# A change to a kernel

A Trainium2 kernel in Tile for eight cores. Each change is traced through the code before it is run; then its result is given, and at the end why.

## The inputs

From the reference program:

~~~python
kernel_name = 'mk_decoder_preln_d1_seqx_r8_ea71b9'
~~~

The reference program's inputs, by name, type and shape, before any split over the cores:

~~~text
x: bfloat16 [16, 128, 256]
fside_S2_0: bfloat16 [128]
ctx_2048: bfloat16 [16, 128, 256]
L0_attn_Wq: bfloat16 [256, 256]
L0_attn_bq: bfloat16 [256]
L0_attn_Wk: bfloat16 [256, 256]
L0_attn_bk: bfloat16 [256]
L0_attn_Wv: bfloat16 [256, 256]
L0_attn_bv: bfloat16 [256]
L0_attn_Wo: bfloat16 [256, 256]
L0_attn_bo: bfloat16 [256]
L0_xattn_k: bfloat16 [16, 256]
L0_ffn_gate_w: bfloat16 [16, 256]
L0_ffn_expert_gate_up: bfloat16 [16, 352, 256]
L0_ffn_expert_down: bfloat16 [16, 256, 176]
L0_ffn_shared_gate_up: bfloat16 [1408, 256]
L0_ffn_shared_down: bfloat16 [256, 704]
L0_ffn_shared_gate_vec: bfloat16 [1, 256]
~~~

## The kernel

This version passes the check below.

~~~python
import contextlib
import numpy as np
import ml_dtypes
import concourse.bass as bass
import concourse.tile as tile
from concourse import mybir
BF = mybir.dt.bfloat16
F32 = mybir.dt.float32
ALU = mybir.AluOpType
ACT = mybir.ActivationFunctionType
AX = mybir.AxisListType
P = 128
NEG = -1.0e30
NCH = 28
def input_shard_spec():
    return {
        "x": (("core_a", "core_b", "hbm"), None, None),
        "ctx_2048": (("core_a", "core_b", "hbm"), None, None),
        "L0_ffn_expert_gate_up": (("core_a", "core_b", "hbm"), None, None),
        "L0_ffn_expert_down": (None, ("core_a", "core_b", "hbm"), None),
        "L0_ffn_shared_gate_up": (("core_a", "core_b", "hbm"), None),
        "L0_ffn_shared_down": (("core_a", "core_b", "hbm"), None),
    }
def _consts():
    bf = ml_dtypes.bfloat16
    d = {}
    e = np.arange(P)
    theta = 10000.0 ** (-(2.0 * ((e % 16) // 2)) / 16.0)
    ang = theta[:, None] * np.arange(P)[None, :]
    cos, sin = np.cos(ang), np.sin(ang)
    sgn = np.where(e % 2 == 0, -1.0, 1.0)[:, None]
    hm = (e[:, None] // 16 == np.arange(8)[None, :]) * 0.25
    d["rope"] = np.concatenate([cos, sgn * sin, hm], axis=1).astype(np.float32)
    ident = np.eye(P)
    mask = np.where(e[None, :] > e[:, None], NEG, 0.0)
    blk = (e[:, None] // 8 == e[None, :] // 8).astype(np.float32)
    row0 = np.zeros((P, P))
    row0[0] = 1.0
    es = np.zeros((P, P))
    es[e // 8, e] = 1.0
    d["bfc"] = np.concatenate([ident, mask, row0, blk, ident[::-1], es], axis=1).astype(bf)
    return d
def kernel(tc: tile.TileContext, ins: dict, outs: list) -> None:
    nc = tc.nc
    V, S, G, T = nc.vector, nc.scalar, nc.gpsimd, nc.tensor
    SP = nc.sync
    out = outs[0]
    C = _consts()
    cd = {k: nc.inline_tensor(v, name="cst_" + k) for k, v in C.items()}
    with contextlib.ExitStack() as st:
        cp = st.enter_context(tc.sbuf_pool(name="const", bufs=1))
        wk = st.enter_context(tc.sbuf_pool(name="work", bufs=2))
        def ct(shape, dt, name):
            return cp.tile(shape, dt, name=name)
        bW = ct([P, 6, 256], BF, "bW")
        V.memset(bW[:, 0:2, :], 0.0)
        wz = ct([P, 512], BF, "wz")
        V.memset(wz[:], 0.0)
        warm = ct([P, 1], F32, "warm")
        V.memset(warm[:], 0.0)
        nhalf = ct([P, 1], F32, "nhalf")
        V.memset(nhalf[:], -0.5)
        S.activation(warm[:], warm[:], ACT.Exp)
        x_sb = ct([P, 2, 256], BF, "x_sb")
        Wqk = ct([P, 4, 2, 256], BF, "Wqk")
        bfc = ct([P, 768], BF, "bfc")
        Wvo = ct([P, 2, 2, 256], BF, "Wvo")
        rope = ct([P, 264], F32, "rope")
        gun = ct([88, 10, 256], BF, "gun")
        dnn = ct([32, 16 * 176 + 768], BF, "dnn")
        V.memset(dnn[:, 2816 + 704 :], 0.0)
        def wload(name):
            return ins["L0_attn_W" + name][:, :].rearrange("(k p) e -> p k e", p=P)
        SP.dma_start(out=x_sb[:, 0, :], in_=ins["x"][0, :, :])
        SP.dma_start(out=Wqk[:, 0], in_=wload("q"))
        SP.dma_start(out=bfc[:], in_=cd["bfc"][:, :])
        SP.dma_start(out=Wqk[:, 1], in_=wload("k"))
        SP.dma_start(out=rope[:], in_=cd["rope"][:, :])
        SP.dma_start(out=x_sb[:, 1, :], in_=ins["x"][1, :, :])
        SP.dma_start(out=gun[:, 2:10], in_=ins["L0_ffn_expert_gate_up"][:, :, :].rearrange("e (q p) h -> p (e q) h", p=88))
        SP.dma_start(out=gun[:, 0:2], in_=ins["L0_ffn_shared_gate_up"][:, :].rearrange("(q p) h -> p q h", p=88))
        SP.dma_start(out=dnn[:, 0:2816].rearrange("p (e i) -> p e i", e=16), in_=ins["L0_ffn_expert_down"][:, :, :].rearrange("e h i -> h e i"))
        SP.dma_start(out=dnn[:, 2816 : 2816 + 704], in_=ins["L0_ffn_shared_down"][:, :])
        SP.dma_start(out=Wvo[:, 0], in_=wload("v"))
        c_sb = ct([P, 2, 256], BF, "c_sb")
        SP.dma_start(out=c_sb[:], in_=ins["ctx_2048"][:, :, :].rearrange("b s e -> s b e"))
        SP.dma_start(out=Wvo[:, 1], in_=wload("o"))
        kpad = nc.dram_tensor("kpad", [16, 384], BF)
        kst = ct([16, 384], BF, "kst")
        toep = ct([P, 16, 256], BF, "toep")
        skip = ct([P, 1], BF, "skip")
        gwn = ct([P, 256], BF, "gwn")
        V.memset(kst[:, 256:384], 0.0)
        V.memset(gwn[:], 0.0)
        mygu = ct([P, 4 * 352], BF, "mygu")
        mysg = ct([P, 2 * 176], BF, "mysg")
        mywd = ct([P, NCH * 32], BF, "mywd")
        egT = ct([P, 4, 8, 352], BF, "egT")
        sgT = ct([P, 2, 1472], BF, "sgT")
        wdT = ct([P, 8, NCH, 32], BF, "wdT")
        V.memset(sgT[:, :, 1408:1472], 0.0)
        ident, maskn, row0, blk, flip = (bfc[:, i * P : (i + 1) * P] for i in range(5))
        esel = bfc[:, 640:768]
        hm = rope[:, 256:264]
        tabs = [rope[:, 0:P], rope[:, P : 2 * P]]
        mask4 = maskn.unsqueeze(1).broadcast_to([P, 4, P])
        ident4 = ident.unsqueeze(1).broadcast_to([P, 4, P])
        bd = ct([P, P], BF, "bd")
        mpad = [ct([P, P], BF, f"mpad{b}") for b in range(2)]
        cwpad = [ct([P, P], BF, f"cwpad{b}") for b in range(2)]
        vaug = [ct([P, 16, 17], BF, f"vaug{b}") for b in range(2)]
        for b in range(2):
            V.memset(mpad[b][:], 0.0)
            V.memset(cwpad[b][:], 0.0)
            V.memset(vaug[b][:], 1.0)
        cT = ct([P, 2, 2, P], BF, "cT")
        cTr = ct([P, 2, 2, P], BF, "cTr")
        cE = ct([P, 2, 2, 16, 8, 8], BF, "cE")
        gwT = ct([P, 2, 17], BF, "gwT")
        x1 = ct([P, 2, 256], F32, "x1")
        x2 = ct([P, 2, 256], F32, "x2")
        ob = [ct([P, 256], BF, f"ob{b}") for b in range(2)]
        every = [ct([P, 8, 256], BF, f"every{b}") for b in range(2)]
        kin = ct([16, 256], BF, "kin")
        ps = st.enter_context(tc.psum_pool(name="ps", bufs=1, reuse_waits="tile"))
        st.enter_context(tc.manual_schedule())
        def pst(shape, dt, tag):
            return ps.tile(shape, dt, name=tag, tag=tag, bufs={"s0": 3, "s1": 2, "pt": 2, "o": 1}[tag])
        def wt(shape, dt, tag, bufs=1):
            return wk.tile(shape, dt, name=tag, tag=tag, bufs=bufs)
        class Batch:
            def __init__(self, b):
                self.b = b
                self.s = f"s{b}"
            def wt(self, shape, dt, tag, bufs=1):
                return wt(shape, dt, f"{tag}_{self.b}", bufs)
            def ln_a(self, src, parts=(0, 1, 2)):
                if 0 in parts:
                    self.src = src
                    self.st6 = self.wt([P, 6], F32, "st6", 2)
                    V.bn_stats(self.st6[:], src)
                if 1 in parts:
                    self.mv = self.wt([P, 2], F32, "mv", 2)
                    V.bn_aggr(self.mv[:], self.st6[:])
                if 2 in parts:
                    ve = self.wt([P, 1], F32, "ve", 2)
                    V.tensor_scalar(ve[:], self.mv[:, 1:2], 1e-5, None, ALU.add)
                    self.rs = self.wt([P, 1], F32, "rs", 2)
                    G.tensor_tensor(self.rs[:], ve[:], nhalf[:], ALU.pow)
            def ln_b(self):
                self.xn = self.wt([P, 256], BF, "xn", 2)
                V.tensor_scalar(self.xn[:], self.src, self.mv[:, 0:1], self.rs[:, 0:1], ALU.subtract, ALU.mult)
            def flip2(self, src, copy=S.copy):
                tp = pst([P, 2, P], BF, "pt")
                for k in range(2):
                    T.transpose(tp[:, k, :], src[:, k * P : (k + 1) * P], ident)
                dst = self.wt([P, 2, P], BF, "tT", 2)
                copy(dst[:], tp[:])
                return dst
            def xnT(self, copy=S.copy):
                self.xT = self.flip2(self.xn, copy)
            def proj(self, rot, fs=(0, 1)):
                if fs[0] == 0:
                    self.pd = pst([P, 4, P], F32, self.s)
                dst = self.pd
                for f in fs:
                    for c in range(2):
                        cs = slice(c * P, (c + 1) * P)
                        o = dst[:, f * 2 + c, :]
                        for k in range(2):
                            T.matmul(o, lhsT=Wqk[:, rot * 2 + f, k, cs], rhs=self.xT[:, k, :], start=(k == 0), stop=False)
                        T.matmul(o, lhsT=bW[:, rot * 2 + f, cs], rhs=row0, start=False, stop=True)
                if rot:
                    self.pr = dst
                else:
                    self.pq = dst
            def projv(self):
                self.pv = pst([P, 256], F32, "pt")
                for k in range(2):
                    T.matmul(self.pv[:], lhsT=self.xT[:, k, :], rhs=Wvo[:, 0, k, :], start=(k == 0), stop=False)
                T.matmul(self.pv[:], lhsT=row0, rhs=bW[:, 4, :], start=False, stop=True)
            def rope1(self):
                self.t1 = self.wt([P, 4, P], BF, "t1")
                V.tensor_tensor(self.t1[:], self.pq[:], tabs[0].unsqueeze(1).broadcast_to([P, 4, P]), ALU.mult)
            def rope2(self, part):
                if part == 0:
                    self.t2 = self.wt([P, 4, P], BF, "t2")
                    V.tensor_tensor(self.t2[:], self.pr[:], tabs[1].unsqueeze(1).broadcast_to([P, 4, P]), ALU.mult)
                else:
                    self.qk = self.wt([P, 2, 2, P], BF, "qk")
                    V.tensor_tensor(
                        self.qk[:].rearrange("p f c s -> p (f c s)"),
                        self.t1[:].rearrange("p f s -> p (f s)"),
                        self.t2[:].rearrange("p f s -> p (f s)"),
                        ALU.add,
                    )
                    self.qbd = self.wt([P, 2, 8, P], BF, "qbd")
            def vcopy(self):
                S.copy(vaug[self.b][:, :, 0:16], self.pv[:].rearrange("p (h d) -> p h d", h=16))
            def heads(self, on_act, on_pool=(), which=range(8)):
                for h in which:
                    if h in on_act:
                        S.activation(self.qbd[:, :, h, :], self.qk[:, 0, :, :], ACT.Copy, scale=hm[:, h : h + 1])
                    else:
                        (G if h in on_pool else V).tensor_scalar(self.qbd[:, :, h, :], self.qk[:, 0, :, :], hm[:, h : h + 1], None, ALU.mult)
            def score(self, g, parts=(0, 1)):
                self.sas = getattr(self, "sas", {})
                if 0 in parts:
                    self.sas[g] = pst([P, 4, P], F32, self.s)
                    T.matmul(self.sas[g][:], lhsT=ident, rhs=mask4, start=True, stop=False)
                if 1 in parts:
                    for j in range(4):
                        h = g * 4 + j
                        T.matmul(self.sas[g][:, j, :], lhsT=self.qbd[:, h // 8, h % 8, :], rhs=self.qk[:, 1, h // 8, :], start=False, stop=(j == 3))
            def rowmax(self, g):
                V.tensor_reduce(mpad[self.b][:, g * 4 : g * 4 + 4], self.sas[g][:], AX.X, ALU.max, negate=True)
            def maxT(self):
                mps = pst([P, P], BF, "pt")
                T.transpose(mps[:], mpad[self.b][:], ident)
                self.mT = self.wt([P, P], BF, "mT")
                S.copy(self.mT[:], mps[:])
            def scoreT(self, g, parts=(0, 1)):
                self.sbs = getattr(self, "sbs", {})
                if 0 in parts:
                    self.sbs[g] = sb = pst([P, 4, P], F32, self.s if g < 2 else "s0")
                    c = g // 2
                    T.matmul(sb[:], lhsT=self.qk[:, 1, c, :], rhs=self.qbd[:, c, (g % 2) * 4 : (g % 2) * 4 + 4, :], start=True, stop=False)
                    if g == 3:
                        T.matmul(sb[:], lhsT=maskn, rhs=ident4, start=False, stop=False)
                if 1 in parts:
                    for j in range(4):
                        h = g * 4 + j
                        T.matmul(self.sbs[g][:, j, :], lhsT=ident[:, h : h + 1].broadcast_to([P, P]), rhs=self.mT[:], start=False, stop=(j == 3))
            def expo(self, g):
                ee = self.wt([P, 4, P], BF, "ee", 4)
                S.activation(ee[:], self.sbs[g][:], ACT.Exp)
                self.lastee = ee
                if g != 3:
                    em = self.wt([P, 4, P], BF, "em", 4)
                    G.affine_select(em[:], ee[:], [[0, 4], [1, P]], ALU.is_ge, 0.0, base=0, channel_multiplier=-1)
                    ee = em
                self.sbs[g] = ee
            def av(self, g):
                if g == 0:
                    self.o = pst([P, 16, 17], F32, "o")
                for j in range(4):
                    h = g * 4 + j
                    T.matmul(self.o[:, h, :], lhsT=self.sbs[g][:, j, :], rhs=vaug[self.b][:, h, :], start=True, stop=True)
            def norm(self):
                r = self.wt([P, 16, 1], F32, "r")
                V.reciprocal(r[:], self.o[:, :, 16:17])
                self.on = self.wt([P, 256], BF, "on")
                V.tensor_tensor(self.on[:].rearrange("p (h d) -> p h d", h=16), self.o[:, :, 0:16], r[:].broadcast_to([P, 16, 16]), ALU.mult)
            def onT(self, copy=S.copy):
                self.oT = self.flip2(self.on, copy)
            def wo(self):
                self.y = pst([P, 256], F32, "pt")
                for k in range(2):
                    T.matmul(self.y[:], lhsT=self.oT[:, k, :], rhs=Wvo[:, 1, k, :], start=(k == 0), stop=False)
                T.matmul(self.y[:], lhsT=row0, rhs=bW[:, 5, :], start=False, stop=True)
            def addx(self):
                V.tensor_tensor(x1[:, self.b, :], self.y[:], x_sb[:, self.b, :], ALU.add)
            def skipcv(self):
                self.cv = self.wt([P, 256], BF, "cv")
                G.tensor_tensor(self.cv[:], self.xn[:], c_sb[:, self.b, :], ALU.mult)
            def skipmm(self):
                self.hk = pst([P, 256], F32, "pt")
                T.matmul(self.hk[:], lhsT=bd[:], rhs=self.cv[:], start=True, stop=True)
            def skipadd(self):
                self.sk = self.wt([P, 256], F32, "sk")
                hs = self.wt([P, 256], F32, "hs")
                S.copy(hs[:], self.hk[:])
                G.tensor_tensor(self.sk[:], hs[:], c_sb[:, self.b, :], ALU.mult)
                G.tensor_tensor(self.sk[:], self.sk[:], x1[:, self.b, :], ALU.add)
            def kvmul(self, l, hh, eng=V):
                if l == hh == 0:
                    self.kv = self.wt([P, 2, 16, 8, 8], BF, "kv")
                    self.z = self.wt([P, 2, 16, 8, 8], BF, "z")
                    self.vT = self.xT[:].rearrange("p l (h i) -> p l h i", h=16)
                hs = slice(hh * 8, hh * 8 + 8)
                eng.tensor_tensor(self.kv[:, l, hs], self.vT[:, l, hs].unsqueeze(2).broadcast_to([P, 8, 8, 8]), cE[:, self.b, l, hs], ALU.mult)
            def conv(self, l, hh):
                yp = pst([P, 8, 8, 8], F32, self.s)
                kv = self.kv
                for h8 in range(8):
                    h = hh * 8 + h8
                    if l == 0:
                        T.matmul(yp[:, h8], lhsT=toep[:, h, P:256], rhs=kv[:, 0, h], start=True, stop=True)
                    else:
                        T.matmul(yp[:, h8], lhsT=toep[:, h, 0:P], rhs=kv[:, 0, h], start=True, stop=False)
                        T.matmul(yp[:, h8], lhsT=toep[:, h, P:256], rhs=kv[:, 1, h], start=False, stop=True)
                self.yps = getattr(self, "yps", {})
                self.yps[l, hh] = yp
            def evac(self, l, hh):
                ysb = self.wt([P, 8, 8, 8], BF, "ysb", 2)
                S.copy(ysb[:], self.yps[l, hh][:])
                self.yps[l, hh] = ysb
            def gate(self, l, hh):
                hs = slice(hh * 8, hh * 8 + 8)
                cTv = cTr[:, self.b, l, :].rearrange("p (h i) -> p h i", h=16)
                V.tensor_tensor(self.z[:, l, hs], self.yps[l, hh][:], cTv[:, hs].unsqueeze(2).broadcast_to([P, 8, 8, 8]), ALU.mult)
            def back(self, l):
                if l == 0:
                    self.hy = pst([P, 256], F32, self.s)
                for i in range(8):
                    T.matmul(
                        self.hy[:, l * P : (l + 1) * P],
                        lhsT=self.z[:, l, :, :, i].rearrange("p h j -> p (h j)"),
                        rhs=flip,
                        start=(i == 0),
                        stop=(i == 7),
                    )
            def addh(self):
                V.tensor_tensor(x2[:, self.b, :], self.sk[:], self.hy[:], ALU.add)
            def logits(self):
                rp = pst([P, 17], F32, "pt")
                for k in range(2):
                    T.matmul(rp[:], lhsT=self.xT[:, k, :], rhs=gwT[:, k, :], start=(k == 0), stop=(k == 1))
                self.rp = rp
            def top4(self):
                rp = self.rp
                m8 = self.wt([P, 8], F32, "m8")
                V.max(m8[:], rp[:, 0:16])
                nm = self.wt([P, 1], F32, "nm")
                V.tensor_scalar(nm[:], m8[:, 0:1], -0.5, None, ALU.mult)
                self.th = th = self.wt([P, 17], F32, "th")
                S.activation(th[:, 0:16], rp[:, 0:16], ACT.Tanh, bias=nm[:, 0:1], scale=0.5)
                S.activation(th[:, 16:17], rp[:, 16:17], ACT.Tanh, scale=0.5)
                self.m8 = m8
            def top(self):
                self.tk = self.wt([P, 16], F32, "top")
                V.tensor_scalar(self.tk[:], self.rp[:, 0:16], self.m8[:, 3:4], None, ALU.is_ge)
            def weigh(self, step):
                th = self.th
                if step == 0:
                    self.den = self.wt([P, 16], F32, "den")
                    V.tensor_scalar(self.den[:], th[:, 0:16], -1.0, 1.0, ALU.mult, ALU.add)
                elif step == 1:
                    V.reciprocal(self.den[:], self.den[:])
                elif step == 2:
                    V.tensor_tensor(self.den[:], self.den[:], self.tk[:], ALU.mult)
                elif step == 3:
                    self.ex = self.wt([P, 16], F32, "ex")
                    self.ssum = self.wt([P, 1], F32, "ssum")
                    V.scalar_tensor_tensor(self.ex[:], th[:, 0:16], 1.0, self.den[:], ALU.add, ALU.mult, accum_out=self.ssum[:])
                    self.sg = self.wt([P, 1], F32, "sg")
                    V.tensor_scalar(self.sg[:], th[:, 16:17], 0.5, 0.5, ALU.mult, ALU.add)
                elif step == 4:
                    V.reciprocal(self.ssum[:], self.ssum[:])
                else:
                    V.tensor_scalar(cwpad[self.b][:, 0:16], self.ex[:], self.ssum[:, 0:1], None, ALU.mult)
            def cwt(self):
                cps = pst([P, P], BF, "s1" if self.b else "pt")
                T.transpose(cps[:], cwpad[self.b][:], ident)
                self.cwT = self.wt([P, P], BF, "cwT")
                V.tensor_copy(self.cwT[:], cps[:])
            def cwb(self):
                cwps = pst([P, P], F32, "pt")
                T.matmul(cwps[:], lhsT=esel, rhs=self.cwT[:], start=True, stop=True)
                self.cwB = self.wt([P, P], BF, "cwB")
                V.tensor_copy(self.cwB[:], cwps[:])
            def gateup(self, it, halves=False):
                gu = pst([P, 2, 2, P], F32, "s1" if (it % 5 in (1, 3) if self.b else it in (3, 4)) else "s0")
                for g, j in ((0, 0), (1, 0), (0, 1), (1, 1)):
                    ch = it * 2 + j
                    for k in range(2):
                        if ch < 6:
                            w = sgT[:, k, g * 704 + ch * P : g * 704 + (ch + 1) * P]
                        else:
                            w = egf[:, k * 2 + g, bass.ds(ch - 6, P, step=22)]
                        T.matmul(gu[:, g, j, :], lhsT=w, rhs=self.xT[:, k, :], start=(k == 0), stop=(k == 1))
                s_ = self.wt([P, 2, P], BF, "s_", 6)
                for js in (slice(0, 1), slice(1, 2)) if halves else (slice(0, 2),):
                    S.activation(s_[:, js], gu[:, 0, js], ACT.Silu)
                self.gus = getattr(self, "gus", {})
                self.gus[it] = (s_, gu)
            def act(self, it, halves=False):
                s_, gu = self.gus[it]
                a_ = self.wt([P, 2, P], BF, "a_", 8)
                for js in (slice(0, 1), slice(1, 2)) if halves else (slice(0, 2),):
                    V.tensor_tensor(a_[:, js], s_[:, js], gu[:, 1, js], ALU.mult)
                self.gus[it] = a_
            def cwmul(self, it, eng=V):
                if it >= 3:
                    h_ = self.wt([P, 2, P], BF, "h_", 6)
                    eng.tensor_tensor(h_[:], self.gus[it][:], self.cwB[:].unsqueeze(1).broadcast_to([P, 2, P]), ALU.mult)
                    self.gus[it] = h_
            def down(self, it):
                if not hasattr(self, "acc"):
                    self.acc = pst([P, 2, 256], F32, "o")
                    self.accs = self.acc[:, 0, :] if self.b == 0 else pst([P, 256], F32, "pt")[:]
                for j in range(2):
                    ch = it * 2 + j
                    T.matmul(self.acc[:, 1, :] if it >= 3 else self.accs, lhsT=self.gus[it][:, j, :], rhs=wdT[:, :, ch, :], start=ch in (0, 6), stop=ch in (5, NCH - 1))
            def partial(self):
                self.fx = self.wt([P, 256], F32, "fx")
                if self.b == 0:
                    S.activation(self.fx[:], self.accs, ACT.Copy, scale=self.sg[:, 0:1])
                    G.tensor_tensor(self.fx[:], self.fx[:], x2[:, self.b, :], ALU.add)
                else:
                    V.tensor_tensor(self.fx[:], self.acc[:, 1, :], x2[:, self.b, :], ALU.add)
            def final(self):
                if self.b == 0:
                    V.tensor_tensor(ob[self.b][:], self.acc[:, 1, :], self.fx[:], ALU.add)
                else:
                    V.scalar_tensor_tensor(ob[self.b][:], self.accs, self.sg[:, 0:1], self.fx[:], ALU.mult, ALU.add)
            def send(self):
                b = self.b
                parts = (slice(0, P),) if b == 0 else (slice(0, 48), slice(48, 88), slice(88, P))
                with tc.collective(replica_groups=[list(range(8))], shared_outs=[every[b][:]], sems=len(parts)) as cc_:
                    for ps_, recv in zip(parts, cc_.sems):
                        cc_.remote_dma_broadcast_einops(every[b][ps_], ob[b][ps_], remote_sem=recv, repeat="R p f -> S p R f")
                    for ps_, recv in zip(parts, cc_.sems):
                        cc_.wait_inc(recv, 16, acquire=[every[b][ps_]])
                for ps_ in parts:
                    SP.dma_start(out=out[:, :, :].rearrange("(r b) s e -> b s r e", b=2)[b, ps_], in_=every[b][ps_])
        egf = egT[:].rearrange("p kg r x -> p kg (r x)")
        wtiles = {}
        def weights_pe():
            wp = pst([P, 8, P], BF, "s0")
            wq = pst([P, 8, P], BF, "s0")
            wtiles["gu"] = [t[:].rearrange("p a b -> p (a b)") for t in (wp, wq)]
            for k in range(2):
                for g in range(2):
                    for e in range(2):
                        for q in range(2):
                            n = g * 4 + e * 2 + q
                            T.transpose(wtiles["gu"][k][:, n * 88 : n * 88 + 88], gun[:, 2 + e * 4 + g * 2 + q, k * P : (k + 1) * P], ident[0:88, 0:88])
            wtiles["sg"] = ws = pst([P, 2, 2, 88], BF, "pt")
            for k in range(2):
                for q in range(2):
                    T.transpose(ws[:, k, q, :], gun[:, q, k * P : (k + 1) * P], ident[0:88, 0:88])
        def weights_pe2(cs):
            if cs[0] == 0:
                wtiles["wd"] = pst([P, NCH, 32], BF, "s0")
            wd = wtiles["wd"]
            for c in cs:
                src = dnn[:, 2816 + c * P : 2816 + (c + 1) * P] if c < 6 else dnn[:, bass.ds(c - 6, P, step=22)]
                T.transpose(wd[:, c, :], src, ident[0:32, 0:32])
        def weights_copy(which):
            if which < 2:
                S.copy(mygu[:, which * 704 : (which + 1) * 704], wtiles["gu"][which][:, 0:704])
            else:
                S.copy(mysg[:], wtiles["sg"][:].rearrange("p k q r -> p (k q r)"))
        def weights_copy2():
            S.copy(mywd[:], wtiles["wd"][:].rearrange("p c h -> p (c h)"))
        sending = tc.collective(replica_groups=[list(range(8))], shared_outs=[egT[:], sgT[:], wdT[:]], sems=3)
        def weights_send(which):
            if which == 0:
                wtiles["cc"] = sending.__enter__()
            cc_ = wtiles["cc"]
            a, b, c = cc_.sems
            if which == 0:
                cc_.remote_dma_broadcast_einops(
                    sgT[:, :, 0:1408].rearrange("p k (r x) -> p k r x", r=8), mysg[:].rearrange("p (k x) -> p k x", k=2), remote_sem=a, repeat="R p k x -> S p k R x"
                )
            elif which == 1:
                cc_.remote_dma_broadcast_einops(egT[:], mygu[:].rearrange("p (g x) -> p g x", g=4), remote_sem=b, repeat="R p g x -> S p g R x")
            else:
                cc_.remote_dma_broadcast_einops(wdT[:].rearrange("p r c h -> p r (c h)"), mywd[:], remote_sem=c, repeat="R p x -> S p R x")
                cc_.wait_inc(a, 16, acquire=[sgT[:]])
                cc_.wait_inc(b, 16, acquire=[egT[:]])
                cc_.wait_inc(c, 16, acquire=[wdT[:]])
                sending.__exit__(None, None, None)
        def swap_w(f):
            w0, w1 = (Wqk[:, f2].rearrange("p k (i two) -> p k i two", two=2) for f2 in (f, f + 2))
            for t_ in range(2):
                V.tensor_copy(w1[:, :, :, t_], w0[:, :, :, 1 - t_])
        def swap_b():
            bv = bW[0:1].rearrange("p f (i two) -> p f i two", two=2)
            for t_ in range(2):
                S.copy(bv[:, 2:4, :, t_], bv[:, 0:2, :, 1 - t_])
        def toeplitz():
            G.tensor_copy(kst[:, 0:256], kin[:, ::-1])
            SP.dma_start(out=kpad[:, :], in_=kst[:])
            SP.dma_start(out=skip[:], in_=ins["fside_S2_0"][:].unsqueeze(1))
            SP.dma_start(out=gwn[0:16, :], in_=ins["L0_ffn_gate_w"][:, :])
            SP.dma_start(out=gwn[16:17, :], in_=ins["L0_ffn_shared_gate_vec"][:, :])
            SP.dma_start(out=toep[:], in_=bass.AP(tensor=kpad[:, :].tensor, offset=0, ap=[[1, P], [384, 16], [1, 256]]))
        cts = {}
        def ctx1(b):
            cts[b] = tp = pst([P, 2, P], BF, "s0" if b else "pt")
            for k in range(2):
                T.transpose(tp[:, k, :], c_sb[:, b, k * P : (k + 1) * P], ident)
            S.copy(cT[:, b, :, :], tp[:])
        PE, COPY = 0, 1
        def ctx2(b, part):
            if part == PE:
                cts[b] = tr = pst([P, 2, P], F32, "pt")
                T.matmul(tr[:], lhsT=flip, rhs=cT[:, b, :, :], start=True, stop=True)
            else:
                S.copy(cTr[:, b, :, :], cts[b][:])
        def ctx3(b, l):
            cTv = cT[:, b, :, :].rearrange("p l (h j) -> p l h j", h=16)
            G.tensor_copy(cE[:, b, l, :, :, :], cTv[:, l, :, :].unsqueeze(3).broadcast_to([P, 16, 8, 8]))
        def rest(part):
            if part == PE:
                cts["gw"] = tp = pst([P, 2, P], BF, "s0")
                for k in range(2):
                    T.transpose(tp[:, k, :], gwn[:, k * P : (k + 1) * P], ident)
            else:
                V.tensor_scalar(bd[:], blk, skip[:, 0:1], None, ALU.mult)
                S.copy(gwT[:], cts["gw"][:, :, 0:17])
        A, B = Batch(0), Batch(1)
        def filler(n):
            fps = pst([P, 512], F32, "s0")
            for _ in range(n):
                T.matmul(fps[:], lhsT=wz[:, 0:P], rhs=wz[:], start=True, stop=True)
        filler(8)
        for f, name in ((0, "q"), (1, "k")):
            G.dma_start(out=bW[0:1, f, :], in_=ins["L0_attn_b" + name][:].unsqueeze(0))
        V.memset(bW[:, 4:6, :], 0.0)
        V.memset(bW[:, 2:4, :], 0.0)
        A.ln_a(x_sb[:, 0, :])
        G.dma_start(out=kin[:], in_=ins["L0_xattn_k"][:, :])
        swap_w(0)
        A.ln_b()
        A.xnT()
        swap_b()
        B.ln_a(x_sb[:, 1, :])
        swap_w(1)
        for f, name in ((4, "v"), (5, "o")):
            G.dma_start(out=bW[0:1, f, :], in_=ins["L0_attn_b" + name][:].unsqueeze(0))
        B.ln_b()
        A.proj(0)
        A.proj(1)
        B.xnT()
        A.rope1()
        A.rope2(0)
        A.rope2(1)
        toeplitz()
        B.proj(0)
        A.heads((1, 4, 6), (7,))
        A.score(0, (0,))
        A.score(2, (0,))
        A.score(1, (0,))
        A.score(0, (1,))
        A.score(2, (1,))
        A.rowmax(0)
        B.proj(1)
        A.score(1, (1,))
        A.rowmax(2)
        A.score(3)
        A.rowmax(1)
        A.projv()
        A.vcopy()
        A.scoreT(0, (0,))
        A.rowmax(3)
        A.scoreT(1, (0,))
        A.maxT()
        A.scoreT(2, (0,))
        A.scoreT(0, (1,))
        A.expo(0)
        B.rope1()
        A.scoreT(1, (1,))
        A.expo(1)
        B.rope2(0)
        A.scoreT(2, (1,))
        A.expo(2)
        B.rope2(1)
        A.scoreT(3)
        A.expo(3)
        B.heads(())
        weights_pe()
        ctx1(0)
        for g in range(4):
            A.av(g)
        weights_copy(2)
        weights_send(0)
        weights_copy(0)
        ctx3(0, 0)
        ctx2(0, PE)
        B.score(0)
        A.norm()
        B.rowmax(0)
        A.onT()
        weights_copy(1)
        weights_send(1)
        B.score(1)
        weights_pe2(range(0, 8))
        ctx2(0, COPY)
        B.rowmax(1)
        ctx3(0, 1)
        A.wo()
        ctx1(1)
        ctx2(1, PE)
        ctx2(1, COPY)
        B.score(2)
        A.addx()
        A.ln_a(x1[:, 0, :])
        weights_pe2(range(8, 28))
        weights_copy2()
        B.score(3)
        rest(PE)
        B.rowmax(2)
        A.ln_b()
        rest(COPY)
        A.xnT()
        filler(2)
        B.rowmax(3)
        A.skipcv()
        A.skipmm()
        B.maxT()
        weights_send(2)
        A.kvmul(0, 0)
        A.kvmul(0, 1)
        A.conv(0, 0)
        A.kvmul(1, 0)
        A.conv(0, 1)
        A.skipadd()
        A.evac(0, 1)
        A.kvmul(1, 1)
        A.conv(1, 0)
        A.gate(0, 0)
        A.evac(1, 0)
        A.conv(1, 1)
        B.scoreT(0)
        B.expo(0)
        A.gate(0, 1)
        A.gate(1, 0)
        B.scoreT(1)
        B.expo(1)
        A.back(0)
        A.gate(1, 1)
        A.back(1)
        A.addh()
        A.ln_a(x2[:, 0, :])
        B.scoreT(2)
        B.expo(2)
        B.scoreT(3)
        B.projv()
        B.expo(3)
        B.vcopy()
        S.activation(warm[:], B.lastee[:, 3, 0:1], ACT.Silu)
        ctx3(1, 0)
        filler(3)
        A.ln_b()
        A.xnT(V.tensor_copy)
        for g in range(4):
            B.av(g)
        filler(1)
        B.norm()
        ctx3(1, 1)
        A.logits()
        A.gateup(0)
        B.onT()
        A.top4()
        A.gateup(1)
        B.wo()
        A.gateup(2)
        A.act(0)
        A.top()
        A.weigh(0)
        A.weigh(1)
        A.act(1)
        B.addx()
        B.ln_a(x1[:, 1, :], (0,))
        A.gateup(3)
        A.weigh(2)
        B.ln_a(None, (1,))
        A.down(0)
        A.weigh(3)
        B.ln_a(None, (2,))
        A.gateup(4)
        A.weigh(4)
        A.act(2)
        A.weigh(5)
        A.gateup(5)
        A.down(1)
        B.ln_b()
        A.cwt()
        A.gateup(6)
        B.xnT()
        A.act(3)
        A.act(4)
        A.act(5)
        A.cwb()
        A.gateup(7)
        B.kvmul(0, 0)
        B.kvmul(1, 1, G)
        B.skipcv()
        A.act(6)
        B.kvmul(0, 1)
        A.cwmul(3)
        B.kvmul(1, 0)
        pe = {
            6: [lambda: B.conv(0, 0), lambda: B.conv(0, 1)],
            7: [lambda: B.conv(1, 0), B.skipmm, lambda: B.conv(1, 1)],
            8: [lambda: B.back(0)],
            12: [B.xnT],
        }
        dve = {
            6: [lambda: B.evac(0, 0), lambda: B.evac(0, 1)],
            7: [lambda: B.gate(0, 0), lambda: B.evac(1, 0), lambda: B.gate(0, 1), B.skipadd, lambda: B.evac(1, 1)],
            8: [lambda: B.gate(1, 0), lambda: B.gate(1, 1), lambda: B.back(1)],
            10: [B.addh, lambda: B.ln_a(x2[:, 1, :])],
            11: [B.ln_b],
        }
        for it in range(6, 14):
            if it > 7:
                A.act(it - 1)
            if it < 12:
                A.gateup(it + 2)
            A.down(it - 4)
            for f in pe.get(it, ()):
                f()
            A.cwmul(it - 2, G if it in (7, 9, 11, 13) else V)
            if it == 8:
                A.partial()
            for f in dve.get(it, ()):
                f()
        A.down(10)
        B.logits()
        B.top4()
        A.act(13)
        A.cwmul(12)
        B.gateup(0)
        B.top()
        B.weigh(0)
        A.down(11)
        B.gateup(1)
        B.weigh(1)
        A.cwmul(13)
        B.weigh(2)
        A.down(12)
        B.gateup(3)
        B.act(0)
        B.weigh(3)
        A.down(13)
        B.gateup(4)
        B.weigh(4)
        B.act(1)
        A.final()
        A.send()
        B.weigh(5)
        B.act(3)
        B.down(0)
        B.gateup(5)
        B.act(4)
        B.cwt()
        B.down(1)
        B.cwb()
        B.cwmul(3)
        B.cwmul(4)
        order = [3, 4, 5, 6, 7, 8, 9, 10, 11, 12, 13, 2]
        for n in range(3, 12):
            it = order[n]
            B.gateup(it, it == 2)
            if n > 3:
                B.down(order[n - 4])
            B.act(order[n - 1])
            B.cwmul(order[n - 1])
        B.down(11)
        B.down(12)
        B.act(2, True)
        B.down(13)
        B.partial()
        B.down(2)
        B.final()
        B.send()
~~~

## The check

Each version is built for the chip and then run in the instruction-level simulator with its race detector on. The run must end, and the outputs must be finite and agree with the reference within bounds. A version can fail by a data race, a semaphore race, a deadlock, NaN or inf, wrong values, a read of memory that it has not written, or a refusal by the build. The simulator fills memory that was never written with NaN and refuses most reads of bytes that still belong to an earlier tile. Tile gives a tile its slot at its first write; tiles of one tag take their slots in the order in which the code first writes them, while other ready work may be reordered; a deadlock over slots is found when the kernel is built.

## Change 1, to the kernel above

~~~diff
--- before.py
+++ after.py
@@ -426,6 +426,7 @@
                         for q in range(2):
                             n = g * 4 + e * 2 + q
                             T.transpose(wtiles["gu"][k][:, n * 88 : n * 88 + 88], gun[:, 2 + e * 4 + g * 2 + q, k * P : (k + 1) * P], ident[0:88, 0:88])
+        def weights_pe1():
             wtiles["sg"] = ws = pst([P, 2, 2, 88], BF, "pt")
             for k in range(2):
                 for q in range(2):
@@ -441,9 +442,9 @@
             if which < 2:
                 S.copy(mygu[:, which * 704 : (which + 1) * 704], wtiles["gu"][which][:, 0:704])
             else:
-                S.copy(mysg[:], wtiles["sg"][:].rearrange("p k q r -> p (k q r)"))
-        def weights_copy2():
-            S.copy(mywd[:], wtiles["wd"][:].rearrange("p c h -> p (c h)"))
+                V.tensor_copy(mysg[:], wtiles["sg"][:].rearrange("p k q r -> p (k q r)"))
+        def weights_copy2(c0, c1):
+            S.copy(mywd[:, c0 * 32 : c1 * 32], wtiles["wd"][:, c0:c1].rearrange("p c h -> p (c h)"))
         sending = tc.collective(replica_groups=[list(range(8))], shared_outs=[egT[:], sgT[:], wdT[:]], sems=3)
         def weights_send(which):
             if which == 0:
@@ -548,6 +549,7 @@
         A.rowmax(3)
         A.scoreT(1, (0,))
         A.maxT()
+        weights_pe1()
         A.scoreT(2, (0,))
         A.scoreT(0, (1,))
         A.expo(0)
@@ -560,71 +562,71 @@
         B.rope2(1)
         A.scoreT(3)
         A.expo(3)
+        weights_copy(2)
+        weights_send(0)
         B.heads(())
         weights_pe()
+        weights_copy(0)
+        weights_copy(1)
         ctx1(0)
         for g in range(4):
             A.av(g)
-        weights_copy(2)
-        weights_send(0)
-        weights_copy(0)
-        ctx3(0, 0)
-        ctx2(0, PE)
+        weights_send(1)
         B.score(0)
         A.norm()
         B.rowmax(0)
         A.onT()
-        weights_copy(1)
-        weights_send(1)
+        ctx3(0, 0)
+        ctx3(0, 1)
         B.score(1)
-        weights_pe2(range(0, 8))
+        A.wo()
+        A.addx()
+        A.ln_a(x1[:, 0, :])
+        ctx2(0, PE)
         ctx2(0, COPY)
         B.rowmax(1)
-        ctx3(0, 1)
-        A.wo()
         ctx1(1)
+        weights_pe2(range(0, 14))
+        weights_copy2(0, 14)
         ctx2(1, PE)
         ctx2(1, COPY)
+        weights_pe2(range(14, 28))
+        rest(PE)
+        rest(COPY)
         B.score(2)
-        A.addx()
-        A.ln_a(x1[:, 0, :])
-        weights_pe2(range(8, 28))
-        weights_copy2()
+        weights_copy2(14, 28)
+        A.ln_b()
+        A.xnT()
+        B.rowmax(2)
+        A.skipcv()
         B.score(3)
-        rest(PE)
-        B.rowmax(2)
-        A.ln_b()
-        rest(COPY)
-        A.xnT()
-        filler(2)
-        B.rowmax(3)
-        A.skipcv()
-        A.skipmm()
-        B.maxT()
-        weights_send(2)
         A.kvmul(0, 0)
+        A.kvmul(1, 1, G)
         A.kvmul(0, 1)
         A.conv(0, 0)
         A.kvmul(1, 0)
         A.conv(0, 1)
+        A.skipmm()
+        weights_send(2)
         A.skipadd()
         A.evac(0, 1)
-        A.kvmul(1, 1)
+        A.gate(0, 0)
         A.conv(1, 0)
-        A.gate(0, 0)
+        B.rowmax(3)
         A.evac(1, 0)
+        A.gate(0, 1)
         A.conv(1, 1)
+        B.maxT()
+        A.gate(1, 0)
+        A.back(0)
+        A.gate(1, 1)
         B.scoreT(0)
         B.expo(0)
-        A.gate(0, 1)
-        A.gate(1, 0)
-        B.scoreT(1)
-        B.expo(1)
-        A.back(0)
-        A.gate(1, 1)
         A.back(1)
         A.addh()
         A.ln_a(x2[:, 0, :])
+        B.scoreT(1)
+        B.expo(1)
         B.scoreT(2)
         B.expo(2)
         B.scoreT(3)
~~~

### Trace

1. Hunks, in order.
- Hunk 1 splits the two-block shared transpose out of `weights_pe` into `weights_pe1` (tag "pt", input `gun[:, 0:2]`).
- Hunk 2 moves the `mysg` copy from ScalarE to VectorE, and makes `weights_copy2(c0, c1)` copy a column range of `wd` into `mywd`.
- Hunk 3 calls `weights_pe1()` after `A.maxT()`.
- Hunk 4 reorders the span from `A.expo(3)` to `B.scoreT(3)`. `weights_send(0)` comes earlier and `weights_send(2)` later. Both `wp`/`wq` copies follow `weights_pe` directly, and `wd` is built 0-13 then 14-27. `A.kvmul(1, 1, G)` moves to GpSimd, `filler(2)` goes, and gates, `B.rowmax(3)`, `B.maxT` and `B.scoreT` are shuffled. Tags touched are "s0" (3 slots), "s1" (2), "pt" (2) and "o" (1).

2. Names and arguments. `wtiles["sg"]` is set only in `weights_pe1`, called before `weights_copy(2)`. `wtiles["gu"]` is set by `weights_pe()`, before `weights_copy(0)` and `(1)`. `weights_copy2` is called as (0, 14) and (14, 28), so `mywd` columns 0:448 and 448:896 are written; NCH*32 = 896 is full cover. `if cs[0] == 0` allocates `wd` for range(0, 14); range(14, 28) begins at 14 and reuses it. All names resolve.

3. Does an "s0" tile wait on a reader that comes later? The order from A's scores is sT0, sT1, sT2, sT3, wp, wq, ctx1(1), wd, gw, c00, c01, c10, c11, hy, then B's sT2 and sT3.
- wp takes sT1's slot (freed by `A.expo(1)`), wq takes sT2's (`A.expo(2)`), and ctx1(1) takes sT3's (`A.expo(3)`). All are earlier.
- wd takes wp's and gw takes wq's; `weights_copy(0)` and `(1)` sit right after `weights_pe()`.
- c00 follows ctx1(1), whose `S.copy(cT...)` is inside ctx1. c01 follows gw, read by `rest(COPY)`. c10 follows wd, last read by `weights_copy2(14, 28)`, before `B.score(3)`.
- c11 follows c00, read by `A.gate(0, 0)`, which now precedes `A.conv(1, 0)`. hy follows c01, read by `A.evac(0, 1)`.
- B's sT2 follows c10 (`A.evac(1, 0)`), and sT3 follows c11 (`A.gate(1, 1)`, before `B.scoreT(0)`).
Every release is earlier in code, so removing `filler(2)` leaves no backward wait here.

4. "pt" order: pv, mps, ws, ctx1(0), onT, y, ctx2(0), ctx2(1), xnT, hk, B's mps, B's pv.
- ws takes pv's slot (`A.vcopy()`). ctx1(0) takes mps's (copied within maxT). onT takes ws's, read by `weights_copy(2)` before `B.heads(())`.
- y follows ctx1(0). ctx2(0) follows onT. ctx2(1) follows y, read by `A.addx()`, earlier. xnT follows `ctx2(0, COPY)`, and hk follows `ctx2(1, COPY)`.
- B's mps follows xnT; B's pv follows hk, read in `A.skipadd()`.
Two slots suffice.

5. "s1": B.score(2) needs `B.rowmax(0)` and score(3) needs `B.rowmax(1)`; both are earlier. B.scoreT(0) needs `B.rowmax(2)`, and scoreT(1) needs the delayed `B.rowmax(3)`, which stands after `A.conv(1, 0)` and before `B.maxT()`. The transpose in maxT therefore sees all sixteen columns of `mpad[1]`. "o" is untouched: `A.norm()` still precedes B.av.

6. Could `weights_copy2(0, 14)` on ScalarE collide with TensorE writing `wd` 14-27 in the same bank? `wd` is 28*32*2 = 1792 bytes, one bank. The Trainium skill's PSUM page says that a TensorE write against a ScalarE read of one bank and quadrant is an error, even at disjoint columns. These are accesses to one tile, however, and Tile's bank-level tracker orders a same-bank pair of different engines within a tensor. The copy is traced before the second transposes, and the second copy after them. Each copy reads only blocks already written. Each transpose output is 32 two-byte elements at unit step, so pairs stay aligned, and nothing in that tile accumulates.

7. Is the new VectorE copy legal? It reads bf16 from PSUM and writes bf16 to SBUF, which the PSUM page allows; the narrow-write rule concerns PSUM outputs only. Its one input is in PSUM. The destination `mysg` is 352 wide, equal to 2*2*88.

8. `A.kvmul(1, 1, G)` reads `self.vT` and `cE[:, 0, 1, 8:16]`, both in SBUF, so GpSimd may run it. `kv` and `vT` are made by `A.kvmul(0, 0)` one line earlier, and `cE` for l=1 by `ctx3(0, 1)` well before. Its output is disjoint from `A.kvmul(0, 1)` and `(1, 0)`. `conv(1, 1)` needs `kv[:, 0]` and `kv[:, 1]` for heads 8-15; both writers are above it.

9. Remaining data order in A.
- `cTr[:, 0]` comes from `ctx2(0, COPY)`, whose input `cts[0]` is set by `ctx2(0, PE)` one line before and not by a later ctx1(0).
- `A.skipmm()` reads `bd`, written in `rest(COPY)`, and `cv`, from `A.skipcv()`.
- `A.gate(0, 1)` reads the `ysb` of evac(0, 1), and `A.gate(1, 0)` that of evac(1, 0); two "ysb" slots hold both.
- `A.back(0)` needs z of l=0, and gates (0, 0) and (0, 1) precede it. `A.gate(1, 1)` writes z of l=1 only, before `A.back(1)`.
- back(1) starts with `start=(i == 0)` in the same bank as back(0). That clears written bits, not data, and back(0)'s group has ended, so its half stays.

10. Collective. `weights_send(0)` enters after `mysg` is copied. `weights_send(1)` follows both halves of `mygu`. `weights_send(2)` follows both halves of `mywd`, and only then come the three `wait_inc` lines and the exit. The first readers of `sgT`, `egT` and `wdT` are in `A.gateup(0)` and `A.down(0)`, after it. Entering earlier exposes the three destinations sooner; the only local write to them is the `sgT` tail memset, at setup, in columns 1408:1472, which no broadcast touches. All cores run one order, so no core waits for a send that a peer places behind its own wait. The lines of the collective's internals are left out.

11. Does TensorE stall for ever on `gun` in `weights_pe1`? Its DMA is in the SP preamble, ahead of the `toeplitz` DMAs, and depends on no compute. The wait can only cost time.

12. Weighing: each changed wait points backward in code order, each moved read has its writer above it, and values are unaltered. The riskiest new access is the ScalarE read of half of `wd` between two TensorE passes over its bank, closed by the same-tile bank ordering of step 6. The next is c11 reusing c00's slot, closed by `A.gate(0, 0)` standing before `A.conv(1, 0)`. The forecast is a pass.

Verdict before the run: it passes the check (chance of passing: 88 in 100).

### Result

The version passed the check.

## Why change 1 passed

A near version read memory that it had not written, or went out of bounds:

~~~text
concourse.bass_interp.WorkerFailure: Worker process crashed during simulation: 1 (exit code 1), 2 (exit code 1), 3 (exit code 1), 4 (exit code 1), 5 (exit code 1), 6 (exit code 1), 7 (exit code 1), 8 (exit code 1)
Worker 1 raised RuntimeError: Attempt to read data for sbuf tensor bd_144 (id: 28) accessed memory that's uninitialized
(The other workers' errors are in this exception's `raised`, and on stderr.)
~~~

From that version to this one:

~~~diff
--- before.py
+++ after.py
@@ -592,4 +592,6 @@
         ctx2(1, COPY)
         weights_pe2(range(14, 28))
+        rest(PE)
+        rest(COPY)
         B.score(2)
         weights_copy2(14, 28)
@@ -599,7 +601,4 @@
         A.skipcv()
         B.score(3)
-        A.skipmm()
-        rest(PE)
-        rest(COPY)
         A.kvmul(0, 0)
         A.kvmul(1, 1, G)
@@ -608,4 +607,5 @@
         A.kvmul(1, 0)
         A.conv(0, 1)
+        A.skipmm()
         weights_send(2)
         A.skipadd()
~~~

The near version broke at the read of `bd`. Its only writer is `V.tensor_scalar(bd[:], blk, skip[:, 0:1], None, ALU.mult)` inside `rest(COPY)`, and its only reader in A is `T.matmul(self.hk[:], lhsT=bd[:], rhs=self.cv[:], start=True, stop=True)` in `A.skipmm()`. The change moves both calls. Here `rest(COPY)` stands before `B.score(2)`, and `A.skipmm()` only after `A.conv(0, 1)`, so Tile records a read after write and the matmul waits. The kernel before the change was protected in the same way: its `rest(COPY)` came before its `A.skipmm()`.

In the near version `A.skipmm()` stood directly above `rest(PE)` and `rest(COPY)`. Tile derives dependencies from the traced accesses, so the matmul had no writer to wait for, and the later write could only be held behind the read. The message, "sbuf tensor bd_144" with memory "that's uninitialized", names exactly that buffer. `B.skipmm` comes far later in either version.

The rule comes from the code order and the message: a tile's writer must be traced before its reader. The near version was not run on a chip, so what its matmul would read from `bd` there is not known.

The trace in hindsight. The forecast was right. Step 9 decided it: `A.skipmm()` reads `bd`, written in `rest(COPY)`; step 12 adds that each moved read has its writer above it. The order of those two calls was not spelled out, and step 12 ranked the `wd` bank and the slot of c11 as riskier, while the near version failed on `bd`. Step 10 misplaces one reader: `A.gateup(0)` reads only `sgT`, and `egT` is first read in `A.gateup(3)`, where `ch` reaches 6; that call also comes after `weights_send(2)`, so the conclusion of the step stands. Recounted: 28*32*2 = 1792 bytes, 2*2*88 = 352, 28*32 = 896, and the slot chains of "s0", "pt" and "s1" hold. Step 10 rests on left-out collective internals; the pass agrees with it, and `wait_inc` only declares a count, which holds this core's later accesses to the acquired buffers. The pass shows no slot deadlock and no race that the detector reports; it settles nothing about bank collisions on a chip.

To carry over. When a reordering moves both a helper that fills a constant tile and the matmul that reads it, find the tile's only writer and check that its call precedes the first reader's call; Tile adds no wait for a write traced later.
